# A change to a kernel

A Trainium2 kernel in Tile for eight cores. Each change is traced through the code before it is run; then its result is given, and at the end why.

## The inputs

From the reference program:

~~~python
kernel_name = 'mk_seq_postln_d1_jaxref_r4_d4c86f'
_drawn_inputs = setup_float32
def setup_float32(seed: int=0):
    np.random.seed(seed)
    _w = jnp.asarray
    def _L0_attn_setup():
        import jax, jax.numpy as jnp
        import numpy as np
        B, T, D = (2, 512, 1024)
        H = 32
        HKV = 1
        HD = D // H
        key = jax.random.key(0)
        ks = jax.random.split(key, 9)
        s = lambda fan_in: 1.0 / np.sqrt(fan_in)
        return {'x': jax.random.normal(ks[0], (B, T, D), dtype=jnp.float32), 'wq_w': jax.random.normal(ks[1], (H * HD, D), dtype=jnp.float32) * s(D), 'wq_b': jax.random.normal(ks[2], (H * HD,), dtype=jnp.float32) * 0.02, 'wk_w': jax.random.normal(ks[3], (HKV * HD, D), dtype=jnp.float32) * s(D), 'wk_b': jax.random.normal(ks[4], (HKV * HD,), dtype=jnp.float32) * 0.02, 'wv_w': jax.random.normal(ks[5], (HKV * HD, D), dtype=jnp.float32) * s(D), 'wv_b': jax.random.normal(ks[6], (HKV * HD,), dtype=jnp.float32) * 0.02, 'wo_w': jax.random.normal(ks[7], (D, H * HD), dtype=jnp.float32) * s(H * HD), 'wo_b': jax.random.normal(ks[8], (D,), dtype=jnp.float32) * 0.02}
    _L0_attn_in = _L0_attn_setup()
    def _L0_ffn_setup():
        import jax, jax.numpy as jnp
        import numpy as np
        FP8_MAX = 448.0
        EPS = 1e-12
        key = jax.random.key(0)
        kx, kw = jax.random.split(key)
        x = jax.random.normal(kx, (8, 512, 1024), dtype=jnp.float32)
        weight = jax.random.normal(kw, (1024, 1024), dtype=jnp.float32) * 0.02
        return {'x': x, 'weight': weight}
    _L0_ffn_in = _L0_ffn_setup()
    _d = {'L0_attn_x': _L0_attn_in['x'], 'L0_attn_wq_w': _L0_attn_in['wq_w'], 'L0_attn_wq_b': _L0_attn_in['wq_b'], 'L0_attn_wk_w': _L0_attn_in['wk_w'], 'L0_attn_wk_b': _L0_attn_in['wk_b'], 'L0_attn_wv_w': _L0_attn_in['wv_w'], 'L0_attn_wv_b': _L0_attn_in['wv_b'], 'L0_attn_wo_w': _L0_attn_in['wo_w'], 'L0_attn_wo_b': _L0_attn_in['wo_b'], 'L0_ffn_weight': _L0_ffn_in['weight']}
    _x0 = _d['L0_attn_x']
    _d['L0_attn_x'] = jax.random.normal(jax.random.fold_in(jax.random.key(0), 1), (2, 2048, 1024), dtype=_x0.dtype)
    del _x0
    return _d
def setup_float32(seed=0):
    import zlib
    import numpy as np
    out = dict(_drawn_inputs(seed))
    spreads = {}
    factors = {'L0_attn_wq_b': 31.818, 'L0_attn_wk_b': 64.0, 'L0_attn_wo_b': 3.015}
    for name, (base, spread) in spreads.items():
        noise = np.random.default_rng([zlib.crc32(name.encode()), seed]).standard_normal(out[name].shape)
        drawn = base * np.exp(spread * noise) if base else spread * noise
        out[name] = jnp.asarray(drawn.astype(out[name].dtype))
    for name, factor in factors.items():
        out[name] = (out[name] * factor).astype(out[name].dtype)
    return out
def setup_inputs():
    return {k: jnp.asarray(v).astype(jnp.bfloat16) for k, v in setup_float32(0).items()}
~~~

## The kernel

This version passes the check below. Lines that stand in the diff are not repeated here, as marked.

~~~python
from concourse import bass, mybir
BF = mybir.dt.bfloat16
F32 = mybir.dt.float32
# ... lines 4 to 34 stand in the diff
    wv, bv = ins["L0_attn_wv_w"], ins["L0_attn_wv_b"]
    wo, bo = ins["L0_attn_wo_w"], ins["L0_attn_wo_b"]
    wf = ins["L0_ffn_weight"]
# ... lines 38 to 115 stand in the diff
        pt = tps[-1][:, a % 2, :, :]
        for d in range(8):
            nc.tensor.transpose(pt[:, d, :], xnat[:, a, d * 128:(d + 1) * 128], ident[:])
        cs = slice(a * 128, (a + 1) * 128)
# ... lines 120 to 442 stand in the diff
~~~

## The check

Each version is built for the chip and then run in the instruction-level simulator with its race detector on. The run must end, and the outputs must be finite and agree with the reference within bounds. A version can fail by a data race, a semaphore race, a deadlock, NaN or inf, wrong values, a read of memory that it has not written, or a refusal by the build. The simulator fills memory that was never written with NaN and refuses most reads of bytes that still belong to an earlier tile. Tile gives a tile its slot at its first write; tiles of one tag take their slots in the order in which the code first writes them, while other ready work may be reordered; a deadlock over slots is found when the kernel is built. The race detector takes semaphore waits and drains, with what follows from them, as order. Queue order serves between TensorE's matmuls and transposes, except in the row-tile case below; on another engine it does not order a compute instruction's write after an earlier compute instruction's read, whatever the distance. It also counts as data races, when nothing orders them, two engines on one PSUM bank and 32-partition quadrant, reads included; two matmuls from different row tiles of one tiling mode into one bank and quadrant; and two Pool instructions in which different Q7 cores both read or both write the same 16 partitions, the cores being counted from each operand's start partition. A wait on an engine's compute instruction covers its earlier compute instructions. Most reads of SBUF or PSUM bytes last written under another tensor's name are refused, padding included.

## Change 1, to the kernel above

~~~diff
--- before.py
+++ after.py
@@ -4,31 +4,29 @@
 ACTF = mybir.ActivationFunctionType
 ALU = mybir.AluOpType
 ENG = mybir.EngineType
-NEG = -1e30
+AX = mybir.AxisListType
 D, H, HD, NT = 1024, 32, 32, 512
 EPS = 1e-5
 PE_NS = 1 / 1.95
-CHUNKS = [
-    (256, 256, [[0, 1], [2, 3], [4, 5], [6, 7], [8, 9, 15], [10, 11, 13, 14], [12]]),
-    (128, 128, [[0, 1, 2, 3], [4, 5, 6, 7]]),
-    (64, 64, [[0, 1, 2, 3]]),
-    (0, 64, [[0, 1]]),
-]
+TILES = [3, 1, 0, 2]
+ALL8 = [list(range(8))]
 def input_shard_spec():
-    return {"L0_attn_x": ("core_a", None, None)}
+    eight = ("core_a", "core_b", "hbm")
+    return {"L0_attn_x": ("core_a", None, None),
+            "L0_attn_wq_w": (eight, None),
+            "L0_attn_wo_w": (None, eight)}
 def kernel(tc, ins, outs):
     nc = tc.nc
     PSUM = bass.MemoryType.PSUM
     with tc.tile_pool(name="const", bufs=1) as cp, \
-         tc.tile_pool(name="nat", bufs=3) as natp, \
-         tc.tile_pool(name="pt", bufs=6) as ptp, \
+         tc.tile_pool(name="pt", bufs=5) as ptp, \
          tc.tile_pool(name="work", bufs=2) as wp, \
          tc.tile_pool(name="ps_s", bufs=2, space=PSUM) as ps_s, \
          tc.tile_pool(name="ps_a", bufs=1, space=PSUM) as ps_a, \
          tc.tile_pool(name="ps_m", bufs=1, space=PSUM) as ps_m, \
-         tc.manual_schedule(engines={ENG.PE, ENG.Activation}):
-        body(tc, nc, ins, outs[0], cp, natp, ptp, wp, ps_s, ps_a, ps_m)
-def body(tc, nc, ins, out, cp, natp, ptp, wp, ps_s, ps_a, ps_m):
+         tc.manual_schedule(engines={ENG.PE, ENG.Activation, ENG.DVE, ENG.Pool, ENG.SP}):
+        body(tc, nc, ins, outs[0], cp, ptp, wp, ps_s, ps_a, ps_m)
+def body(tc, nc, ins, out, cp, ptp, wp, ps_s, ps_a, ps_m):
     x = ins["L0_attn_x"]
     wq, bq = ins["L0_attn_wq_w"], ins["L0_attn_wq_b"]
     wk, bk = ins["L0_attn_wk_w"], ins["L0_attn_wk_b"]
@@ -38,78 +36,76 @@
     def after(dma, dep, why):
         tc.add_manual_dep(dma.ins, dep.ins.name,
                           mybir.DependencyInfo(mybir.DependencyClass.Sync, mybir.DependencyReason.DATA), reason=why)
-    ident = cp.tile([128, 128], BF, name="ident")
-    ones = cp.tile([128, 512], BF, name="ones")
-    nc.vector.memset(ident[:], 1.0)
-    nc.vector.memset(ones[:], 1.0)
-    nc.gpsimd.affine_select(out=ident[:], in_=ident[:], pattern=[[-1, 128]], compare_op=ALU.is_equal,
-                            fill=0.0, base=0, channel_multiplier=1)
-    nc.scalar.preload_act_table_set("natural_log_exp_and_others")
+    pid_s = nc.sync.partition_id()
+    c_s = nc.sync.snap(pid_s % 4)
     wkvn = cp.tile([64, D], BF, name="wkvn")
     nc.scalar.dma_start(out=wkvn[0:32, :], in_=wk[:, :])
     nc.scalar.dma_start(out=wkvn[32:64, :], in_=wv[:, :])
+    wqn = cp.tile([128, D], BF, name="wqn")
+    nc.scalar.dma_start(out=wqn[:], in_=wq[:, :])
+    xr = x[0].rearrange("(j c) d -> c j d", c=4)
+    xnat = cp.tile([128, 4, D], BF, name="xnat")
+    for a in range(4):
+        nc.sync.dma_start(out=xnat[:, a, :],
+                          in_=xr[bass.ds(c_s, 1), a * 128:(a + 1) * 128, :].rearrange("o j d -> (o j) d"))
     bnat = cp.tile([32, 128], BF, name="bnat")
+    ident = cp.tile([128, 128], BF, name="ident")
+    ones = cp.tile([128, 512], BF, name="ones")
+    nc.vector.memset(ones[:], 1.0)
+    nc.vector.memset(ident[:], 1.0)
     nc.vector.memset(bnat[:], 0.0)
     row = lambda b: b[:].rearrange("(o p) -> o p", o=1)
     nc.scalar.dma_start(out=bnat[16:17, 0:32], in_=row(bk))
     nc.scalar.dma_start(out=bnat[16:17, 32:64], in_=row(bv))
     nc.scalar.dma_start(out=bnat[0:8, :], in_=bq[:].rearrange("(h p) -> h p", p=128))
     nc.scalar.dma_start(out=bnat[8:16, :], in_=bo[:].rearrange("(h p) -> h p", p=128))
-    pid_s = nc.sync.partition_id()
-    c_s = nc.sync.snap(pid_s % 4)
-    xr = x[0].rearrange("(j c) d -> c j d", c=4)
-    xnat = cp.tile([128, 4, D], BF, name="xnat")
-    for a in range(4):
-        nc.sync.dma_start(out=xnat[:, a, :],
-                          in_=xr[bass.ds(c_s, 1), a * 128:(a + 1) * 128, :].rearrange("o j d -> (o j) d"))
-    wqn, won = [], []
-    late = []
-    for h in range(8):
-        t = natp.tile([128, D], BF, name="wqn", tag="wn", bufs=10)
-        dma = nc.sync.dma_start(out=t[:], in_=wq[h * 128:(h + 1) * 128, :])
-        wqn.append(t)
-        if h >= 4:
-            late.append(dma)
-    wfn = cp.tile([128, 8, D], BF, name="wfn")
-    for i in range(4):
-        late.append(nc.sync.dma_start(out=wfn[:, 2 * i:2 * i + 2, :],
-                                      in_=wf[256 * i:256 * (i + 1), :].rearrange("(k p) n -> p k n", p=128)))
-    for o in range(8):
-        t = natp.tile([128, D], BF, name="won", tag="wn", bufs=10)
-        late.append(nc.sync.dma_start(out=t[:], in_=wo[o * 128:(o + 1) * 128, :]))
-        won.append(t)
+    nc.scalar.preload_act_table_set("natural_log_exp_and_others")
+    nc.gpsimd.affine_select(out=ident[:], in_=ident[:], pattern=[[-1, 128]], compare_op=ALU.is_equal,
+                            fill=0.0, base=0, channel_multiplier=1)
     m4 = cp.tile([32, 4, 128], BF, name="m4")
-    nc.gpsimd.memset(m4[:], 0.0)
+    nc.vector.memset(m4[:], 1.0)
     nc.gpsimd.affine_select(out=m4[:].rearrange("j c (e i) -> j c e i", e=4),
                             in_=m4[:].rearrange("j c (e i) -> j c e i", e=4),
                             pattern=[[1, 4], [-1, 4], [-4, 32]], compare_op=ALU.is_ge,
-                            fill=NEG, base=0, channel_multiplier=4)
+                            fill=0.0, base=0, channel_multiplier=4)
+    pd = [cp.tile([128, 4, 4, 4, 128], BF, name=f"pd{i}") for i in range(2)]
+    def zero_pd(eng, i):
+        for e in range(1, 4):
+            eng.memset(pd[i][:, e, :, :, 0:32 * e], 0.0)
+    zero_pd(nc.gpsimd, 0)
     pid_v = nc.vector.partition_id()
     c_v = nc.vector.snap(pid_v % 4)
     b_v = nc.vector.snap(pid_v // 4)
-    pid_g = nc.gpsimd.partition_id()
-    b_g = nc.gpsimd.snap(pid_g // 4)
-    mask = cp.tile([128, 128], BF, name="mask")
-    for g in range(4):
-        nc.vector.tensor_copy(mask[32 * g:32 * g + 32, :],
-                              m4[:, bass.ds(c_v, 1), :].rearrange("j o p -> j (o p)"))
-    warm = ps_m.tile([128, 512], F32, name="warm", tag="m")
+    msel = cp.tile([32, 128], BF, name="msel")
+    nc.vector.tensor_copy(msel[:], m4[:, bass.ds(c_v, 1), :].rearrange("j o p -> j (o p)"))
+    warm = ps_s.tile([128, 512], F32, name="warm", tag="s")
     for i in range(8):
         nc.tensor.matmul(warm[:], ones[:, 0:128], ones[:], start=True, stop=True)
     wkvT = cp.tile([128, 8, 64], BF, name="wkvT")
     biasT = cp.tile([128, 32], F32, name="biasT")
+    mask = cp.tile([128, 32], BF, name="mask")
     pt = ps_a.tile([128, 8, 64], BF, name="tpa", tag="a")
     for d in range(8):
         nc.tensor.transpose(pt[:, d, :], wkvn[:, d * 128:(d + 1) * 128], ident[0:64, 0:64])
     nc.vector.tensor_copy(wkvT[:], pt[:])
-    pt = ps_m.tile([128, 32], BF, name="tpb", tag="m")
-    nc.tensor.transpose(pt[:], bnat[:], ident[0:32, 0:32])
-    nc.vector.tensor_copy(biasT[:], pt[:])
+    wqTl = cp.tile([128, 8, 128], BF, name="wqTl")
+    pt = ps_m.tile([128, 8, 128], BF, name="tpq", tag="m")
+    for d in range(8):
+        nc.tensor.transpose(pt[:, d, :], wqn[:, d * 128:(d + 1) * 128], ident[:])
+    nc.vector.tensor_copy(wqTl[:], pt[:])
+    pt = ps_a.tile([128, 64], BF, name="tpb", tag="a")
+    nc.tensor.transpose(pt[:, 0:32], bnat[:], ident[0:32, 0:32])
+    nc.tensor.transpose(pt[:, 32:64], msel[:], ident[0:32, 0:32])
+    nc.vector.tensor_copy(biasT[:], pt[:, 0:32])
+    nc.vector.tensor_copy(mask[:], pt[:, 32:64])
     xT = cp.tile([128, 8, NT], BF, name="xT")
     kvl = cp.tile([64, NT], BF, name="kvl")
     pkv = ps_m.tile([64, 512], F32, name="pkv", tag="m")
     tps = []
-    kv_evac = None
+    def kv_mm(a):
+        cs = slice(a * 128, (a + 1) * 128)
+        for d in range(8):
+            nc.tensor.matmul(pkv[:, cs], wkvT[:, d, :], xT[:, d, cs], start=(d == 0), stop=(d == 7))
     for a in range(4):
         if a % 2 == 0:
             tps.append(ps_s.tile([128, 2, 8, 128], BF, name="tp", tag="s"))
@@ -120,323 +116,349 @@
         nc.vector.tensor_copy(xT[:, 0:5, cs], pt[:, 0:5, :])
         nc.scalar.copy(xT[:, 5:8, cs], pt[:, 5:8, :])
         if a:
-            kv_mm(nc, pkv, wkvT, xT, a - 1)
-    kv_mm(nc, pkv, wkvT, xT, 3)
+            kv_mm(a - 1)
+    kv_mm(3)
     kv_evac = nc.vector.tensor_scalar(kvl[:], pkv[:], biasT[0:64, 16:17], None, op0=ALU.add)
-    for dma in late:
-        after(dma, kv_evac, "let the K/V exchange go first")
+    wfn = cp.tile([128, 8, D], BF, name="wfn")
+    won = cp.tile([128, 8, 128], BF, name="won")
+    dma = nc.sync.dma_start(out=won[:], in_=wo[:, :].rearrange("(k p) c -> p k c", p=128))
+    after(dma, kv_evac, "let the K/V exchange go first")
+    for i in range(4):
+        nc.sync.dma_start(out=wfn[:, 2 * i:2 * i + 2, :],
+                          in_=wf[256 * i:256 * (i + 1), :].rearrange("(k p) n -> p k n", p=128))
+    wqT = cp.tile([128, 8, 8, 128], BF, name="wqT")
     kva = cp.tile([64, 8, NT], BF, name="kva")
-    with tc.collective(replica_groups=[list(range(8))], shared_outs=[kva[:]], sems=1) as cc:
-        (recv,) = cc.sems
-        inc = cc.remote_dma_broadcast_einops(kva[:], kvl[:], remote_sem=recv, repeat="R p f -> S p R f")
-        cc.wait_inc(recv, inc, acquire=[kva[:]])
+    with tc.collective(replica_groups=ALL8, shared_outs=[wqT[:], kva[:]], sems=2) as cc:
+        s0, s1 = cc.sems
+        i0 = cc.remote_dma_broadcast_einops(wqT[:].rearrange("p r d h -> p r (d h)"),
+                                            wqTl[:].rearrange("p d h -> p (d h)"),
+                                            remote_sem=s0, repeat="R p f -> S p R f")
+        i1 = cc.remote_dma_broadcast_einops(kva[:], kvl[:], remote_sem=s1, repeat="R p f -> S p R f")
+        cc.wait_inc(s0, i0, acquire=[wqT[:]])
+        cc.wait_inc(s1, i1, acquire=[kva[:]])
+    zero_pd(nc.vector, 1)
     qT = cp.tile([128, 8, NT], BF, name="qT")
-    woT = cp.tile([128, 8, D], BF, name="woT")
-    wfc = cp.tile([128, 8, D], BF, name="wfc")
     xbT = cp.tile([128, 8, NT], BF, name="xbT")
-    wmean = cp.tile([128, D], BF, name="wmean")
-    def mm_pieces(mms, per):
-        out_, cur, cols = [], [], 0
-        for c, f in mms:
+    kT = cp.tile([128, 16, 4, 32], BF, name="kT")
+    vT = cp.tile([32, 16, 4, 32], BF, name="vT")
+    vv = cp.tile([128, 16, 33], BF, name="vv")
+    nc.vector.memset(vv[:, :, 32:33], 1.0)
+    for o in range(8):
+        nc.vector.tensor_scalar(xbT[:, o, :], xT[:, o, :], biasT[:, 8 + o:9 + o], None, op0=ALU.add)
+    def pieces(mms, per, hold):
+        out_, cur, cols, first = [], [], 0, True
+        for i, (c, f) in enumerate(mms):
             cur.append(f)
             cols += c
-            if cols >= per:
-                out_.append((cols * PE_NS, cur))
-                cur, cols = [], 0
-        if cur:
-            out_.append((cols * PE_NS, cur))
-        return [(c, (lambda fs=fs: [f() for f in fs])) for c, fs in out_]
+            if cols >= per or i == len(mms) - 1:
+                lastp = i == len(mms) - 1
+                out_.append((cols * PE_NS, first, hold if lastp else 0, (lambda fs=cur: [f() for f in fs])))
+                cur, cols, first = [], 0, False
+        return out_
+    def run(items):
+        for it in items:
+            it[3]()
     def q_items(h):
+        st = {}
+        def mm(d):
+            if d == 0:
+                st["pq"] = ps_m.tile([128, 512], F32, name="pk", tag="m")
+            nc.tensor.matmul(st["pq"][:], wqT[:, h, d, :], xT[:, d, :], start=(d == 0), stop=(d == 7))
+            if d == 7:
+                nc.vector.tensor_scalar(qT[:, h, :], st["pq"][:], biasT[:, h:h + 1], None, op0=ALU.add)
+        return pieces([(512, lambda d=d: mm(d)) for d in range(8)], 1024, 900)
+    woT = cp.tile([128, 8, D], BF, name="woT")
+    def wo_items():
         st = {}
         def tr(d):
             if d == 0:
-                st["pt"] = ps_m.tile([128, 8, 128], BF, name="tpm", tag="m")
-                st["w"] = wp.tile([128, 8, 128], BF, name="wqT", tag="wqT")
-            nc.tensor.transpose(st["pt"][:, d, :], wqn[h][:, d * 128:(d + 1) * 128], ident[:])
+                st["p"] = ps_m.tile([128, 8, 128], BF, name="tpo", tag="m")
+            nc.tensor.transpose(st["p"][:, d, :], won[:, d, :], ident[:])
             if d == 7:
-                nc.vector.tensor_copy(st["w"][:], st["pt"][:])
-        def mm(d):
-            if d == 0:
-                st["pq"] = ps_m.tile([128, 512], F32, name="pk", tag="m")
-            nc.tensor.matmul(st["pq"][:], st["w"][:, d, :], xT[:, d, :], start=(d == 0), stop=(d == 7))
-            if d == 7:
-                nc.vector.tensor_scalar(qT[:, h, :], st["pq"][:], biasT[:, h:h + 1], None, op0=ALU.add)
-        return (mm_pieces([(128, lambda d=d: tr(d)) for d in range(8)], 1024)
-                + mm_pieces([(512, lambda d=d: mm(d)) for d in range(8)], 1536))
-    def wo_tr_items(o):
+                woS = cp.tile([128, D], BF, name="woS")
+                woC = cp.tile([128, D], BF, name="woC")
+                sm = cp.tile([128, 2], F32, name="wsum")
+                nc.vector.tensor_copy(woS[:], st["p"][:].rearrange("p d h -> p (d h)"))
+                nc.vector.reduce_sum(sm[:, 0:1], woS[:], axis=AX.X)
+                nc.vector.tensor_scalar(sm[:, 1:2], sm[:, 0:1], 1.0 / D, None, op0=ALU.mult)
+                nc.vector.tensor_scalar(woC[:], woS[:], sm[:, 1:2], None, op0=ALU.subtract)
+                with tc.collective(replica_groups=ALL8, shared_outs=[woT[:]], sems=1) as cc:
+                    (recv,) = cc.sems
+                    inc = cc.remote_dma_broadcast_einops(woT[:], woC[:], remote_sem=recv, repeat="R p f -> S p R f")
+                    cc.wait_inc(recv, inc, acquire=[woT[:]])
+        return pieces([(128, lambda d=d: tr(d)) for d in range(8)], 1024, 900)
+    def xmean_items():
         st = {}
-        def tr(d):
-            if d == 0:
-                st["pt"] = ps_m.tile([128, 8, 128], BF, name="tpm", tag="m")
-            nc.tensor.transpose(st["pt"][:, d, :], won[o][:, d * 128:(d + 1) * 128], ident[:])
-            if d == 7:
-                nc.vector.tensor_copy(woT[:, :, o * 128:(o + 1) * 128], st["pt"][:])
-        return mm_pieces([(128, lambda d=d: tr(d)) for d in range(8)], 1024)
-    def mean_items(n):
-        st = {}
-        sl = slice(n * 512, (n + 1) * 512)
         def mm(d):
             if d == 0:
                 st["p"] = ps_m.tile([128, 512], F32, name="pk", tag="m")
-            nc.tensor.matmul(st["p"][:], ones[:, 0:128], wfn[:, d, sl], start=(d == 0), stop=(d == 7))
+            nc.tensor.matmul(st["p"][:], ones[:, 0:128], xbT[:, d, :], start=(d == 0), stop=(d == 7))
             if d == 7:
-                nc.vector.tensor_scalar(wmean[:, sl], st["p"][:], 1.0 / D, None, op0=ALU.mult)
-                for k in range(8):
-                    nc.gpsimd.tensor_tensor(wfc[:, k, sl], wfn[:, k, sl], wmean[:, sl], op=ALU.subtract)
-        return mm_pieces([(512, lambda d=d: mm(d)) for d in range(8)], 1536)
-    AT = [cp.tile([128, 8, nq], BF, name=f"AT{ci}") for ci, (_, nq, _) in enumerate(CHUNKS)]
-    hT = [cp.tile([128, 8, nq], BF, name=f"hT{ci}") for ci, (_, nq, _) in enumerate(CHUNKS)]
-    hs = [cp.tile([128, 8, nq], BF, name=f"hs{ci}") for ci, (_, nq, _) in enumerate(CHUNKS)]
-    def wo_items(ci):
-        q0, nq, _ = CHUNKS[ci]
-        per = 512 // nq
-        items = []
-        for ob in range(8 // per):
-            st = {}
-            def mm(k, h, ob=ob, st=st):
-                o = ob * per + k
-                if k == 0 and h == 0:
-                    st["p"] = ps_m.tile([128, per, nq], F32, name="pk", tag="m")
-                nc.tensor.matmul(st["p"][:, k, :], woT[:, h, o * 128:(o + 1) * 128], AT[ci][:, h, :],
-                                 start=(h == 0), stop=(h == 7))
-                if k == per - 1 and h == 7:
-                    os = slice(ob * per, (ob + 1) * per)
-                    nc.vector.tensor_tensor(hT[ci][:, os, :], st["p"][:], xbT[:, os, q0:q0 + nq], op=ALU.add)
-                    nc.gpsimd.tensor_tensor(hs[ci][:, os, :], hT[ci][:, os, :], hT[ci][:, os, :], op=ALU.mult)
-            items += mm_pieces([(nq, lambda k=k, h=h, mm=mm: mm(k, h)) for k in range(per) for h in range(8)], 1536)
-        return items
-    def ffn_items(ci):
-        q0, nq, _ = CHUNKS[ci]
-        items = []
-        T = min(128, nq)
-        for tq in range(nq // T):
-            ts = slice(tq * T, (tq + 1) * T)
-            st = {}
-            def half(n, i, st=st, ts=ts):
-                if i == 0:
-                    if n == 0:
-                        st["u"] = wp.tile([128, D], F32, name="u", tag="u")
-                        st["st"] = wp.tile([128, 2, 6], F32, name="st", tag="st")
-                    st["p"] = ps_m.tile([128, 512], F32, name="pk", tag="m")
-                p = st["p"]
-                if i < 8:
-                    nc.tensor.matmul(p[0:T, :], hT[ci][:, i, ts], wfc[:, i, n * 512:(n + 1) * 512],
-                                     start=(i == 0), stop=False, skip_group_check=True)
-                else:
-                    d = i - 8
-                    nc.tensor.matmul(p[0:T, d * 128:(d + 1) * 128], hT[ci][:, 4 * n + d, ts], ident[:],
-                                     start=False, stop=(d == 3), skip_group_check=True)
-                if i == 11:
-                    us = st["u"][0:T, n * 512:(n + 1) * 512]
-                    nc.vector.tensor_copy(us, p[0:T, :])
-                    nc.vector.bn_stats(st["st"][0:T, n, :], us)
-            def stats(st=st, ts=ts):
-                ps = ps_m.tile([128, 2], F32, name="pst", tag="m")
-                for k, src in enumerate((hT, hs)):
-                    for d in range(8):
-                        nc.tensor.matmul(ps[0:T, k:k + 1], src[ci][:, d, ts], ones[:, 0:1],
-                                         start=(d == 0), stop=(d == 7))
-                s = wp.tile([128, 8], F32, name="sm", tag="sm")
-                st["s"] = s
-                s_ = s[0:T]
-                nc.vector.tensor_scalar(s_[:, 0:2], ps[0:T], 1.0 / D, None, op0=ALU.mult)
-                nc.vector.tensor_tensor(s_[:, 2:3], s_[:, 0:1], s_[:, 0:1], op=ALU.mult)
-                nc.vector.scalar_tensor_tensor(s_[:, 3:4], s_[:, 1:2], EPS, s_[:, 2:3], op0=ALU.add, op1=ALU.subtract)
-            def fin(st=st, tq=tq):
-                s, u = st["s"][0:T], st["u"][0:T]
-                mvt = wp.tile([128, 2], F32, name="mv", tag="mv")
-                mv = mvt[0:T]
-                nc.vector.bn_aggr(mv, st["st"][0:T])
-                nc.vector.scalar_tensor_tensor(s[:, 4:5], s[:, 3:4], EPS, mv[:, 1:2], op0=ALU.mult, op1=ALU.add)
-                def act():
-                    nc.scalar.activation(s[:, 5:6], s[:, 4:5], ACTF.Ln)
-                    nc.scalar.activation(s[:, 6:7], s[:, 5:6], ACTF.Exp, scale=-0.5)
-                    y = wp.tile([128, D], BF, name="y", tag="y")
-                    nc.vector.tensor_scalar(y[0:T], u, mv[:, 0:1], s[:, 6:7], op0=ALU.subtract, op1=ALU.mult)
-                    send(y, q0 + tq * T, T)
-                delay(4, act)
-            items += mm_pieces([(512 if i < 8 else 128, lambda n=n, i=i, half=half: half(n, i))
-                                for n in (0,) for i in range(12)], 1536)
-            items.append((16 * 40.0, stats))
-            items += mm_pieces([(512 if i < 8 else 128, lambda n=n, i=i, half=half: half(n, i))
-                                for n in (1,) for i in range(12)], 1536)
-            items.append((0.0, fin))
-        return items
-    def send(y, j0, T):
-        ya = wp.tile([128, 8, D], BF, name="ya", tag="ya", bufs=1)
-        with tc.collective(replica_groups=[list(range(8))], shared_outs=[ya[:]], sems=1) as cc:
-            (recv,) = cc.sems
-            inc = cc.remote_dma_broadcast_einops(ya[0:T], y[0:T], remote_sem=recv, repeat="R p f -> S p R f")
-            cc.wait_inc(recv, inc, acquire=[ya[:]])
-        for b in range(2):
-            o = out[b].rearrange("(j c) d -> j c d", c=4)
-            nc.sync.dma_start(out=o[j0:j0 + T, :, :], in_=ya[0:T, 4 * b:4 * b + 4, :])
+                xm = cp.tile([128, NT], BF, name="xm")
+                nc.vector.tensor_scalar(xm[:], st["p"][:], 1.0 / D, None, op0=ALU.mult)
+                nc.vector.tensor_tensor(xbT[:], xbT[:], xm[:].unsqueeze(1).to_broadcast([128, 8, NT]), op=ALU.subtract)
+        return pieces([(512, lambda d=d: mm(d)) for d in range(8)], 1024, 900)
     delayed = []
     now = [0]
     def delay(n, f):
         delayed.append((now[0] + n, f))
-    fill = []
-    def run(items):
-        for _, f in items:
-            f()
+    def post_items(t, A):
+        qs = slice(t * 128, (t + 1) * 128)
+        AT = wp.tile([128, 8, 128], BF, name="AT", tag="AT")
+        hT = wp.tile([128, 8, 128], BF, name="hT", tag="hT")
+        hs = wp.tile([128, 8, 128], BF, name="hs", tag="hs")
+        u = wp.tile([128, D], F32, name="u", tag="u")
+        bs = wp.tile([128, 2, 6], F32, name="bs", tag="bs")
+        s = wp.tile([128, 8], F32, name="sm", tag="sm")
+        st = {}
+        def tr(h):
+            if h == 0:
+                st["p"] = ps_m.tile([128, 8, 128], BF, name="tpt", tag="m")
+            nc.tensor.transpose(st["p"][:, h, :], A[:, h * 128:(h + 1) * 128], ident[:])
+            if h == 7:
+                nc.vector.tensor_copy(AT[:], st["p"][:])
+        def wom(ob, k, h):
+            o = ob * 4 + k
+            if k == 0 and h == 0:
+                st["p"] = ps_m.tile([128, 4, 128], F32, name="pk", tag="m")
+            nc.tensor.matmul(st["p"][:, k, :], woT[:, h, o * 128:(o + 1) * 128], AT[:, h, :],
+                             start=(h == 0), stop=(h == 7))
+            if k == 3 and h == 7:
+                os = slice(ob * 4, ob * 4 + 4)
+                nc.vector.tensor_tensor(hT[:, os, :], st["p"][:], xbT[:, os, qs], op=ALU.add)
+                nc.gpsimd.tensor_tensor(hs[:, os, :], hT[:, os, :], hT[:, os, :], op=ALU.mult)
+        def half(n, i):
+            if i == 0:
+                st["p"] = ps_m.tile([128, 512], F32, name="pk", tag="m")
+            p = st["p"]
+            if i < 8:
+                nc.tensor.matmul(p[:], hT[:, i, :], wfn[:, i, n * 512:(n + 1) * 512],
+                                 start=(i == 0), stop=False, skip_group_check=True)
+            else:
+                d = i - 8
+                nc.tensor.matmul(p[:, d * 128:(d + 1) * 128], hT[:, 4 * n + d, :], ident[:],
+                                 start=False, stop=(d == 3), skip_group_check=True)
+            if i == 11:
+                us = u[:, n * 512:(n + 1) * 512]
+                nc.vector.tensor_copy(us, p[:])
+                nc.vector.bn_stats(bs[:, n, :], us)
+        def stats():
+            ps = ps_m.tile([128, 1], F32, name="pst", tag="m")
+            for d in range(8):
+                nc.tensor.matmul(ps[:], hs[:, d, :], ones[:, 0:1], start=(d == 0), stop=(d == 7))
+            nc.vector.tensor_scalar(s[:, 0:1], ps[:], 1.0 / D, EPS, op0=ALU.mult, op1=ALU.add)
+        def fin():
+            mv = wp.tile([128, 2], F32, name="mv", tag="mv")
+            nc.vector.bn_aggr(mv[:], bs[:])
+            nc.vector.scalar_tensor_tensor(s[:, 1:2], s[:, 0:1], EPS, mv[:, 1:2], op0=ALU.mult, op1=ALU.add)
+            def act():
+                nc.scalar.activation(s[:, 2:3], s[:, 1:2], ACTF.Ln)
+                nc.scalar.activation(s[:, 3:4], s[:, 2:3], ACTF.Exp, scale=-0.5)
+                y = wp.tile([128, D], BF, name="y", tag="y")
+                nc.vector.tensor_scalar(y[:], u[:], mv[:, 0:1], s[:, 3:4], op0=ALU.subtract, op1=ALU.mult)
+                send(y, t * 128)
+            delay(2, act)
+        ffn = lambda n: pieces([(512 if i < 8 else 128, lambda i=i: half(n, i)) for i in range(12)], 1024, 1400)
+        items = pieces([(128, lambda h=h: tr(h)) for h in range(8)], 1024, 900)
+        for ob in range(2):
+            items += pieces([(128, lambda k=k, h=h, ob=ob: wom(ob, k, h)) for k in range(4) for h in range(8)],
+                            1024, 900)
+        return items + ffn(0) + [(8 * 25.0, True, 400, stats)] + ffn(1) + [(0.0, False, 0, fin)]
+    def send(y, j0):
+        ya = wp.tile([128, 8, D], BF, name="ya", tag="ya", bufs=1)
+        with tc.collective(replica_groups=ALL8, shared_outs=[ya[:]], sems=1) as cc:
+            (recv,) = cc.sems
+            inc = cc.remote_dma_broadcast_einops(ya[:], y[:], remote_sem=recv, repeat="R p f -> S p R f")
+            cc.wait_inc(recv, inc, acquire=[ya[:]])
+        for b in range(2):
+            o = out[b].rearrange("(j c) d -> j c d", c=4)
+            nc.sync.dma_start(out=o[j0:j0 + 128, :, :], in_=ya[:, 4 * b:4 * b + 4, :])
     run(q_items(0))
-    kT = cp.tile([128, 16, 4, 32], BF, name="kT")
-    vT = cp.tile([32, 16, 4, 32], BF, name="vT")
-    vv = cp.tile([128, 16, 32], BF, name="vv")
-    def spread(eng, b, dst, p0, n0, n1):
-        for e in range(4):
-            src = kva[p0:p0 + 32, bass.ds(b * 4 + e, 1), n0 * 32:n1 * 32].rearrange("p o (n i) -> p (o n) i", i=32)
-            eng.tensor_copy(dst[:, n0:n1, e, :], src)
-    def spread4(eng, b, dst, p0, n0, n1):
-        src = kva[p0:p0 + 32, bass.ds(b * 4, 4), n0 * 32:n1 * 32].rearrange("p e (n i) -> p n e i", i=32)
-        eng.tensor_copy(dst[:, n0:n1, :, :], src)
-    for g in range(4):
-        spread4(nc.vector, b_v, kT[32 * g:32 * g + 32], 0, 0, 4)
-    spread4(nc.vector, b_v, vT[:], 32, 0, 16)
-    for g in range(4):
-        spread4(nc.vector if g < 2 else nc.gpsimd, b_v if g < 2 else b_g, kT[32 * g:32 * g + 32], 0, 4, 16)
-    def v_items():
-        def f():
-            pv = ps_m.tile([128, 16, 32], BF, name="pv", tag="m")
-            for n in range(16):
-                nc.tensor.transpose(pv[:, n, :], vT[:, n, :, :].rearrange("p c i -> p (c i)"), ident[0:32, 0:32])
-            nc.vector.tensor_copy(vv[:], pv[:])
-        return [(700.0, f)]
-    groups = []
-    for ci, (q0, nq, kgs) in enumerate(CHUNKS):
-        hpb = 256 // nq
-        wmax = max(sum(min(nq, q0 + nq - 32 * kb) for kb in kg) for kg in kgs)
-        hpu = 1
-        while len(kgs) == 1 and hpu < hpb and 2 * hpu * wmax <= 512:
-            hpu *= 2
-        for hb in range(0, 8, hpb):
-            gl = []
-            for h0 in range(hb, hb + hpb, hpu):
-                for kg in kgs:
-                    gl.append([(h, kb) for h in range(h0, h0 + hpu) for kb in kg])
-            for i, segs in enumerate(gl):
-                groups.append(dict(ci=ci, hb=hb, hpb=hpb, segs=segs, first=i == 0, last=i == len(gl) - 1,
-                                   lastc=i == len(gl) - 1 and hb + hpb == 8))
-    for G in groups:
-        q0, nq, _ = CHUNKS[G["ci"]]
-        off = 0
-        G["lay"] = []
-        for h, kb in G["segs"]:
-            js = max(0, 32 * kb - q0)
-            G["lay"].append((h, kb, js, nq - js, off))
-            off += nq - js
-        G["w"] = off
-        G["p"] = {}
-    units = [(gi, g) for gi in range(len(groups)) for g in range(4)]
-    triples = []
-    for u in units:
-        if triples and len(triples[-1]) < 3 and groups[triples[-1][0][0]]["w"] == groups[u[0]]["w"]:
-            triples[-1].append(u)
-        else:
-            triples.append([u])
+    run(q_items(1))
+    def spread(dst, p0, n0, n1):
+        src = kva[p0:p0 + 32, bass.ds(b_v * 4, 4), n0 * 32:n1 * 32].rearrange("p e (n i) -> p n e i", i=32)
+        nc.vector.tensor_copy(dst[:, n0:n1, :, :], src)
+    for n0, n1 in ((0, 4), (4, 16)):
+        for g in range(4):
+            spread(kT[32 * g:32 * g + 32], 0, n0, n1)
+        if n0 == 0:
+            spread(vT[:], 32, 0, 16)
+    units = []
+    avgroups = []
+    def full_units(t, o):
+        ids = []
+        for m in range(2 * t):
+            ids.append([])
+            for g in range(4):
+                ids[-1].append(len(units))
+                units.append(dict(kind=("f",), g=g, w=512, hg=2 * o + 1,
+                                  mm=[(2 * m + k, 2 * o, 2, t * 128, 128, k * 256) for k in range(2)]))
+        return ids
+    pdn = [0]
+    def diag_units(t, pr):
+        buf = pdn[0] % 2
+        pdn[0] += 1
+        ids = {}
+        for e, parts in ((0, ((0, 0),)), (1, ((1, 0),)), (2, ((2, 0), (3, 256)))):
+            for g in range(4):
+                for ee, _ in parts:
+                    ids.setdefault(ee, []).append(len(units))
+                units.append(dict(kind=("d", e, buf, pr, t), g=g, w=[512, 384, 384][e], hg=4 * pr + 3,
+                                  parts=parts,
+                                  mm=[(4 * t + ee, 4 * pr, 4, t * 128 + 32 * ee, 128 - 32 * ee, off)
+                                      for ee, off in parts]))
+        return buf, ids
+    for t in TILES:
+        for pr in range(2):
+            o = 2 * pr
+            f0 = full_units(t, o)
+            buf, dg = diag_units(t, pr)
+            f1 = full_units(t, o + 1)
+            for oo, fu in ((o, f0), (o + 1, f1)):
+                seq = []
+                df = [("d", e, buf, dg[e]) for e in range(4)]
+                ff = [("f", m, fu[m]) for m in range(2 * t)]
+                seq = ff + df if oo == o else df + ff
+                for i, q in enumerate(seq):
+                    avgroups.append(dict(t=t, o=oo, q=q, first=i == 0, last=i == len(seq) - 1,
+                                         need=max(q[-1])))
+    triples = [list(range(i, min(i + 3, len(units)))) for i in range(0, len(units), 3)]
     def emit_s(tr):
         s = ps_s.tile([128, 3, 512], F32, name="s", tag="s")
-        for ki in range(max(len(groups[gi]["lay"]) for gi, _ in tr)):
-            diag = []
-            for si, (gi, g) in enumerate(tr):
-                G = groups[gi]
-                if ki >= len(G["lay"]):
-                    continue
-                q0, nq, _ = CHUNKS[G["ci"]]
-                h, kb, js, n, off = G["lay"][ki]
-                isd = 32 * kb >= q0
-                nc.tensor.matmul(s[:, si, off:off + n], kT[32 * g:32 * g + 32, kb, :, :].rearrange("p c i -> p (c i)"),
-                                 qT[32 * g:32 * g + 32, h, q0 + js:q0 + nq], start=True, stop=not isd)
-                if isd:
-                    diag.append((si, g, off))
-            for si, g, off in diag:
-                nc.tensor.matmul(s[:, si, off:off + 32], mask[32 * g:32 * g + 32, :],
-                                 ident[32 * g:32 * g + 32, 32 * g:32 * g + 32], start=False, stop=True)
+        for k in range(2):
+            for si, ui in enumerate(tr):
+                U = units[ui]
+                if k < len(U["mm"]):
+                    kb, h0, nh, q0, w, off = U["mm"][k]
+                    g = U["g"]
+                    nc.tensor.matmul(s[:, si, off:off + nh * w], kT[32 * g:32 * g + 32, kb, :, :].rearrange("p c i -> p (c i)"),
+                                     qT[32 * g:32 * g + 32, h0:h0 + nh, q0:q0 + w], start=True, stop=True)
         return s
+    SC = float(HD) ** -0.5
+    def emit_exp(tr, s):
+        p = None
+        ns = 0.0
+        i = 0
+        while i < len(tr):
+            U = units[tr[i]]
+            j = i
+            while j < len(tr) and units[tr[j]]["kind"] == U["kind"]:
+                j += 1
+            if U["kind"][0] == "f":
+                if p is None:
+                    p = ptp.tile([128, 3, 512], BF, name="p", tag="p")
+                nc.scalar.activation(p[:, i:j, :], s[:, i:j, :], ACTF.Exp, scale=SC)
+                for a in range(i, j):
+                    units[tr[a]]["loc"] = (p, a)
+                ns += (j - i) * 512 / 1.2 + 51
+            else:
+                buf = U["kind"][2]
+                g0 = U["g"]
+                for ee, off in U["parts"]:
+                    w = 128 - 32 * ee
+                    dst = pd[buf][:, ee, g0:g0 + j - i, :, :]
+                    nc.scalar.activation(dst[:, :, :, 32 * ee:128],
+                                         s[:, i:j, off:off + 4 * w].rearrange("p n (h q) -> p n h q", h=4),
+                                         ACTF.Exp, scale=SC)
+                    dm = dst[:, :, :, 32 * ee:32 * ee + 32].rearrange("p n h q -> p (n h) q")
+                    nc.vector.tensor_tensor(dm, dm, mask[:].unsqueeze(1).to_broadcast([128, 4 * (j - i), 32]), op=ALU.mult)
+                    ns += (j - i) * 4 * w / 1.2 + 51
+            i = j
+        return ns
     avt = {}
-    def emit_av(gi):
-        G = groups[gi]
-        ci, hb, hpb = G["ci"], G["hb"], G["hpb"]
-        q0, nq, _ = CHUNKS[ci]
+    At = {}
+    def emit_av(G):
+        t, o = G["t"], G["o"]
         if G["first"]:
-            avt[0] = ps_a.tile([128, 512], F32, name="av", tag="a")
+            avt[0] = ps_a.tile([128, 8, 33], F32, name="av", tag="a")
+            if o == 0:
+                At[t] = wp.tile([128, D], BF, name="A", tag="A")
         a = avt[0]
-        for si, (h, kb, js, n, off) in enumerate(G["lay"]):
-            last = G["last"] and si == len(G["lay"]) - 1
-            c0 = (h - hb) * nq + js
-            for k, lhs in ((0, vv[:, kb, :]), (1, ones[:, 0:32])):
+        q = G["q"]
+        lst = []
+        if q[0] == "f":
+            for k in range(2):
                 for g in range(4):
-                    p, sl = G["p"][g]
-                    nc.tensor.matmul(a[32 * g:32 * g + 32, k * 256 + c0:k * 256 + c0 + n], lhs, p[:, sl, off:off + n],
-                                     start=G["first"] and si == 0 and k == 0, stop=last,
-                                     tile_position=(0, 32 * g), skip_group_check=True)
+                    p, sl = units[q[2][g]]["loc"]
+                    for hl in range(2):
+                        lst.append((hl * 4 + g, 2 * q[1] + k, p[:, sl, (k * 2 + hl) * 128:(k * 2 + hl) * 128 + 128]))
+        else:
+            e, buf = q[1], q[2]
+            for g in range(4):
+                for hl in range(2):
+                    lst.append((hl * 4 + g, 4 * t + e, pd[buf][:, e, g, (o % 2) * 2 + hl, :]))
+        for i, (h, kb, lhs) in enumerate(lst):
+            nc.tensor.matmul(a[:, h, :], lhs, vv[:, kb, :], start=G["first"] and i == 0, stop=G["last"],
+                             skip_group_check=True)
         if G["last"]:
-            ac = wp.tile([128, 512], F32, name="ac", tag="ac")
-            nc.vector.tensor_copy(ac[:], a[:])
-            rc = wp.tile([128, 256], F32, name="rc", tag="rc")
-            nc.vector.reciprocal(rc[:], ac[:, 256:512])
-            nc.gpsimd.tensor_tensor(AT[ci][:, hb:hb + hpb, :].rearrange("p h q -> p (h q)"), ac[:, 0:256], rc[:],
-                                    op=ALU.mult)
-        if G["lastc"]:
-            fill.extend(wo_items(ci))
-            fill.extend(ffn_items(ci))
-    for h in range(1, 8):
-        fill.extend(q_items(h))
-        if h == 1:
-            fill.extend(v_items())
-    v_at = 4 + 0
-    for n in range(2):
-        fill.extend(mean_items(n))
-    for o in range(8):
-        fill.extend(wo_tr_items(o))
-    for o in range(8):
-        nc.vector.tensor_scalar(xbT[:, o, :], xT[:, o, :], biasT[:, 8 + o:9 + o], None, op0=ALU.add)
-    stiles = {}
-    pend = []
+            rc = wp.tile([128, 8], F32, name="rc", tag="rc")
+            nc.vector.reciprocal(rc[:], a[:, :, 32])
+            nc.vector.tensor_tensor(At[t][:, o * 256:(o + 1) * 256].rearrange("p (h e) -> p h e", e=32), a[:, :, 0:32],
+                                    rc[:].unsqueeze(2).to_broadcast([128, 8, 32]), op=ALU.mult)
+            if o == 3:
+                fill.extend(post_items(t, At[t]))
+        return len(lst) * 25.0
+    fill = []
+    qdone = [1]
+    def qmark(h):
+        def f():
+            qdone[0] = h
+        return (0.0, False, 0, f)
+    for h in range(2, 8):
+        fill.extend(q_items(h) + [qmark(h)])
+        if h == 3:
+            fill.extend(wo_items())
+    fill.extend(xmean_items())
+    pe = [0.0]
+    misc = [0.0]
+    def do_fill(it):
+        c, need, hold, f = it
+        if need:
+            pe[0] = max(pe[0], misc[0])
+        f()
+        pe[0] += c
+        if hold:
+            misc[0] = pe[0] + hold
+    def need_q(tr):
+        h = max(units[u]["hg"] for u in tr)
+        while qdone[0] < h:
+            do_fill(fill.pop(0))
     N = len(triples)
-    stiles[0] = emit_s(triples[0])
-    stiles[1] = emit_s(triples[1])
-    run(fill[:5])
-    del fill[:5]
-    credit = 0.0
+    stiles = {0: emit_s(triples[0]), 1: emit_s(triples[1])}
+    pv = ps_m.tile([128, 16, 32], BF, name="pv", tag="m")
+    for n in range(16):
+        nc.tensor.transpose(pv[:, n, :], vT[:, n, :, :].rearrange("p c i -> p (c i)"), ident[0:32, 0:32])
+    nc.vector.tensor_copy(vv[:, :, 0:32], pv[:])
+    act_end = 500.0
+    sready = {0: 0.0, 1: 400.0}
+    pe[0] = 1800.0
+    avq = list(avgroups)
     for t in range(N):
         now[0] = t
         tr = triples[t]
-        w = groups[tr[0][0]]["w"]
-        n = len(tr)
-        p = ptp.tile([128, 3, 512], BF, name="p", tag="p")
-        nc.scalar.activation(p[:, 0:n, 0:w], stiles.pop(t)[:, 0:n, 0:w], ACTF.Exp, scale=float(HD) ** -0.5)
+        act_start = max(act_end, sready[t] + 250)
+        act_prev = act_end
+        act_end = act_start + emit_exp(tr, stiles.pop(t))
         for f in [f for k, f in delayed if k <= t]:
             f()
         delayed[:] = [(k, f) for k, f in delayed if k > t]
-        credit = min(credit + n * w / 1.2 + 60 - n * w / 3 * PE_NS - 220, 2500)
-        if t % 2 == 0 or len(pend) > 2:
-            while pend:
-                gi = pend.pop(0)
-                emit_av(gi)
-                credit -= 2 * groups[gi]["w"] * PE_NS + 60
-            credit -= 110
-        else:
-            credit -= 110
-            while fill and credit > fill[0][0] * 0.5:
-                c, f = fill.pop(0)
-                f()
-                credit -= c
-        for gi, g in tr:
-            groups[gi]["p"][g] = (p, tr.index((gi, g)))
-            if len(groups[gi]["p"]) == 4:
-                pend.append(gi)
+        while avq and avq[0]["need"] < tr[0] and (pe[0] < act_end + 300 or len(avq) and avq[0]["need"] < tr[0] - 9):
+            pe[0] = pe[0] + emit_av(avq.pop(0))
+        while fill and pe[0] + fill[0][0] < act_end + 400 and not (fill[0][1] and misc[0] > pe[0] + 100):
+            do_fill(fill.pop(0))
         if t + 2 < N:
+            need_q(triples[t + 2])
+            pe[0] = max(pe[0], act_end + 150) + 108
             stiles[t + 2] = emit_s(triples[t + 2])
-    for gi in pend:
-        emit_av(gi)
+            pe[0] += 263
+            sready[t + 2] = pe[0]
+            pe[0] += 108
+    while avq:
+        emit_av(avq.pop(0))
     while fill or delayed:
-        while fill:
-            fill.pop(0)[1]()
-        for _, f in delayed:
+        if fill:
+            fill.pop(0)[3]()
+        now[0] += 1
+        for f in [f for k, f in delayed if k <= now[0]]:
             f()
-        delayed.clear()
-def kv_mm(nc, pkv, wkvT, xT, a):
-    cs = slice(a * 128, (a + 1) * 128)
-    for d in range(8):
-        nc.tensor.matmul(pkv[:, cs], wkvT[:, d, :], xT[:, d, cs], start=(d == 0), stop=(d == 7))
+        delayed[:] = [(k, f) for k, f in delayed if k > now[0]]
~~~

### Trace

1. The hunks in order.
 - Header: `NEG` and `CHUNKS` go, `AX`, `TILES`, `ALL8` come. wq and wo are sharded eight ways. `natp` goes, `pt` drops to 5 slots, and DVE, Pool and SP join the manual order.
 - Prologue: DMAs are reordered. `m4` becomes a 0/1 mask, `pd[0..1]` is zeroed, `msel` is new, `warm` moves to tag "s", `wqTl` and `tpq` are new, and the mask goes through the PE.
 - Exchange: `wqT` and `kva` share one collective with two semaphores.
 - Middle: q, wo and mean items. wo is centred and broadcast; `xbT` is centred.
 - Attention: 128-query tiles, S units, exp into `p` or `pd`, AV with queries on partitions and a ones column in `vv`.
 - Schedule: `avq`, `fill`, `need_q`, `delayed`.

2. Does PSUM fit? `s` is 3 x 2 KiB, twice: 6 banks. `ps_a` takes 1 (`av` is 8x33x4 = 1056 B) and `ps_m` 1. Total 8. `tp` is 4 KiB inside a 3-bank slot; `tpq` is 2 KiB.

3. SBUF in bytes per partition. Const: wkvn 2048, wqn 2048, xnat 8192, bnat 256, ident 256, ones 1024, m4 1024, pd 32768, msel 256, wkvT 1024, biasT 128, mask 64, wqTl 2048, xT 8192, kvl 1024, wfn 16384, won 2048, wqT 16384, kva 8192, qT 8192, xbT 8192, kT 4096, vT 4096, vv 1056, woT 16384, woS and woC 4096, wsum 32, xm 1024. That is 150528. `p` adds 15360. `wp` is AT, hT, hs, y, A at 2048, u 4096, bs 64, sm, mv, rc 32 each: 14496, doubled 28992. `ya` adds 16384. Total 211264. The Trainium skill's SBUF page leaves about 208 KiB, so about 1,500 bytes remain. It fits.

4. Is the mask right? `m4` keeps 1 where 4j + c - e - 4i >= 0, and the key in `kT[:, kb, e, i]` sits at position 4(32kb+i)+e, the query at 4j+c. `msel` is `[32 j, 128 (e i)]`; its transpose gives `mask[(e i), j]`, multiplied into `32 * ee:32 * ee + 32`. Columns below 32ee come from `zero_pd` and are never written by exp, whose destination starts at `32 * ee`. Correct.

5. S layouts. Full unit: two key blocks, each 2 heads x 128 at `k * 256`, filling 512. Diagonal e=0: 4x128 = 512; e=1: 4x96 = 384; e=2: 4x64 at 0 and 4x32 at 256. exp reads exactly `off:off + 4 * w`. Nothing unwritten is read. Row tiles: one unit has one g and its own bank `si`; a slot is refilled only after its exp. No two row tiles share a bank unordered.

6. AV. `lhs` is `[128 keys, 128 queries]`, `vv[:, kb, :]` is `[128, 33]`, output `a[:, h, :]`. `start` is set only on the first matmul, clearing the bank's bits in all four quadrants; the other seven heads overwrite first and accumulate later. This is the PSUM page's idiom of `first_mm` only on the first matmul, with disjoint columns. Head index `hl*4+g` at `o*256` is head 8o+4hl+g, matching `A[:, h * 128:...]`. `vv` column 32 is memset; columns 0:32 are copied before the loop. The reciprocal and multiply each take one PSUM tensor.

7. Can `pd` be overwritten before its AV is written? Units: t=3 0-119, t=1 120-175, t=0 176-199, t=2 200-287. Buffer 1 holds units 156-167 and is rewritten from 188 (triple 62). By then every group with need <= 3*61-10 = 173 has been emitted, and groups ahead of the readers need at most 167. Buffer 0: readers need 139, rewrite at 176, emitted up to 161. Closed by `avq[0]["need"] < tr[0] - 9`.

8. Can five `p` slots lock? exp t reuses the slot of t-5 in a run of full triples. Its last reader may need unit 3t-10, which is forced in iteration t, after exp t in the text but before S(t+2) on PE. PE reaches it, unless that AV waits for an `av` evacuation queued on DVE behind something that waits for exp t (a mask, or `y`). Normal lag: PE stands near the previous `act_end`+629 while the limit is about `act_end`+1631, so AV follows one triple behind. A `need_q` burst delays `sready`, so the modelled ACT catches up within two triples. The extreme is not reached in this hand model.

9. `A` has two slots. The third, t=0, is written near triple 63 and needs post(3)'s transposes, queued near triple 40. Before it the fill holds six q items at about 2100 ns, wo 525 and xmean 2100: about 15 µs, against 40 triples with roughly 550 ns spare in a full one. So those are drained in time. The fourth, t=2, is written near triple 76 and needs post(1)'s transposes, queued near 59 behind about 9.7 µs of post(3). Triples 40 to 59 give about 9 µs and the next ones more. It is met with some margin. This is the tightest deadlock place, since a blocked DVE would also block `ps_m`.

10. Is `ps_m` used in a nested way? After `pv`, every user goes through `fill` in list order, and `need_q` pops the same list. `stats` lies between finished halves. One slot suffices.

11. q readiness: `hg` of a triple's units is tested before `emit_s(triples[t + 2])`; triples 0 and 1 need hg 1, run in advance. `qmark` follows the evacuation.

12. Arithmetic of the norm. `woC` removes the mean over outputs, and `xm` the mean over features from `xbT`, so `hT` is centred and raw `wfn` replaces `wfc`. `s0 = E[h²]+EPS`, then `s0*EPS + var(u)`: the same formula as before, without the mean term. `xmean` precedes every post item in `fill`.

13. The new collectives. `wqT[:, R, d, h]` receives rank R's wq rows, and q uses `wqT[:, h, d, :]`; `woT[:, R, :]` receives wo columns of block R. This needs shard order equal to rank. `b = pid // 4` with x on `core_a` supports the major axis; the order of `core_b` and `hbm` is not shown by a line. Each source has its own semaphore, and each wait names its acquired tile.

14. Other operands: `spread` has one input, so unequal partitions are legal; Pool touches only SBUF; `reduce_sum` writes F32. `won` waits for `kv_evac`, and wfn loads follow on SP. The final loop advances `now[0]`, so every delayed `act` is emitted.

15. Nothing certain was found. The riskiest new accesses are the two `A` slots and five `p` slots under full manual order, held by the `tr[0] - 9` clause and early draining of `fill`; shard order comes next. The forecast is a pass, with deadlock the main alternative.

Verdict before the run: it passes the check (chance of passing: 71 in 100).

### Result

The version passed the check.

## Why change 1 passed

A near version deadlocked:

~~~text
concourse.bass_interp.DeadlockException: Deadlock detected!
Tile pst_3156 (needed by I-3157, InstMatmult from kernel.py::248) is waiting for a slot of tag 'm' of pool 'ps_m' (bufs=1); all of that tag's slots are held by pk_3141.
Tile u_2935 (needed by I-3154, InstTensorCopy from kernel.py::243) is waiting for a slot of tag 'u' (without tag= or offset=, a tile's tag is its name) of pool 'work' (bufs=2); all of that tag's slots are held by u_1881, u_2134.
If the tiles on a line above must be live at the same time, raise bufs= for their tag or give some of them another tag.
[cut]
~~~

From that version to this one:

~~~diff
--- before.py
+++ after.py
@@ -457,7 +457,8 @@
         emit_av(avq.pop(0))
     while fill or delayed:
-        while fill:
+        if fill:
             fill.pop(0)[3]()
-        for _, f in delayed:
+        now[0] += 1
+        for f in [f for k, f in delayed if k <= now[0]]:
             f()
-        delayed.clear()
+        delayed[:] = [(k, f) for k, f in delayed if k > now[0]]
~~~

The easiest break was the two-slot tag `u` at the tail. A `u` slot is freed only after `act` has written `y` from it, and `fin` hands `act` to `delay(2, act)`.

DVE is under `manual_schedule`, so a `y` emitted late queues behind the next tile's `tensor_copy(us, p[:])`. The near version's `while fill:` emitted all remaining items before any delayed `act`. The message shows the result: `u_2935` waits in I-3154, an InstTensorCopy, while `u_1881` and `u_2134` hold both slots. DVE keeps the order of emission, so slots still held at that copy mean that their `y` reads stood behind it. That copy also frees `pk_3141`, so `pst_3156`, the `stats` tile, waits too.

Here `if fill:` pops one item, then `now[0] += 1` releases due acts. An `act` from a `fin` popped there is emitted after one further item. The next tile's first `u` copy is its 14th item: 1 transpose piece, 8 `wom` pieces, then the fifth of `ffn(0)`.

The old kernel has the same tail, but its manual engines were only PE and Activation. DVE could likely move `y` ahead (not run). The rule comes from the message and from first-write slots under a fixed engine order.

On a chip. No chip run of this version is shown, and a pass in the simulator leaves that open.

The trace in hindsight. The forecast was right. One slip is found, without effect on the verdict: step 1 puts the zeroing of both `pd` buffers in the prologue, but `zero_pd(nc.vector, 1)` stands after the exchange.

The deciding place was nearly missed. Step 14 says "every delayed `act` is emitted", which is true, but the near version's `for _, f in delayed:` also emitted them all; what matters is emission before the first `u` copy of the tile two places later, and no step counts the `u` slots. Step 10's "One slot suffices" depends on that same copy not being blocked. Step 15 named `A` and `p` instead.

The recounts of step 3 (211264 bytes, about 1,500 left), step 7 (units to 287) and step 9 (9.7 µs for post(3)) hold. Step 13 rested on an unseen shard order, step 8 on a hand model; for this build and these inputs the pass settles both, and the slot margins of step 9.

To carry over. When work is deferred past other emissions on an engine under manual order, count the pool slots that the deferred reader frees, and check that it is emitted before the write that needs the next slot, in the drain loop as well as the main loop.
